# A change to a kernel

A Trainium2 kernel in Tile for eight cores. Each change is traced through the code before it is run; then its result is given, and at the end why.

## The inputs

From the reference program:

~~~python
kernel_name = 'mk_conv_attn_hybrid_d2_conv_nchw128_r4_6133c3'
~~~

The reference program's inputs, by name, type and shape, before any split over the cores:

~~~text
x: bfloat16 [16, 32, 56, 56]
L0_conv_w2: bfloat16 [32, 32, 1, 3]
L0_conv_p6w: bfloat16 [1, 32, 7, 1]
L0_conv_w7: bfloat16 [32, 1, 1, 5]
L0_conv_w8: bfloat16 [32, 1, 5, 5]
L0_conv_p9w: bfloat16 [1, 1, 7, 32]
L1_attn_Wq: bfloat16 [32, 32]
L1_attn_bq: bfloat16 [32]
L1_attn_Wk: bfloat16 [32, 32]
L1_attn_bk: bfloat16 [32]
L1_attn_Wv: bfloat16 [32, 32]
L1_attn_bv: bfloat16 [32]
L1_ffn_router_w: bfloat16 [32, 8]
L1_ffn_router_b: bfloat16 [8]
L1_ffn_expert_w: bfloat16 [8, 32, 32]
L1_ffn_expert_b: bfloat16 [8, 32]
~~~

## The kernel

This version passes the check below. Parts that the changes do not touch are left out, as marked.

~~~python
import ml_dtypes
import numpy as np
import concourse.bass as bass
import concourse.tile as tile
from concourse import mybir
AF = mybir.ActivationFunctionType
ALU = mybir.AluOpType
AX = mybir.AxisListType
BF = mybir.dt.bfloat16
F32 = mybir.dt.float32
I32 = mybir.dt.int32
C = 32
NB = 4
TB = 784
W = 56
R = 14
HALO = 4
PW = 68
XSW = 64
# ... lines 20 to 67 left out
def kernel(tc, ins, outs):
# ... lines 69 to 74 left out
    V, A, P_, PE, SY = nc.vector, nc.scalar, nc.gpsimd, nc.tensor, nc.sync
    from contextlib import ExitStack
    with ExitStack() as es:
        cp = es.enter_context(tc.sbuf_pool(name="cp", bufs=1))
        sp = es.enter_context(tc.sbuf_pool(name="sp", bufs=1))
# ... lines 80 to 86 stand in the diff
        def b3(ap):
            return ap.rearrange("p (b f) -> p b f", b=4)
        def bc(ap, n):
# ... lines 90 to 97 stand in the diff
        tb = sp.tile([128, 896], F32, name="tb")
        sqt = sp.tile([128, 28, 33], F32, name="sqt")
        def load_xr(s, engs):
# ... lines 101 to 111 stand in the diff
        A.activation(junk[:], one[:], AF.Exp)
        load_xr(0, [SY, SY, A, A])
        cst = cp.tile([128, cnp.shape[1]], BF, name="cst")
        (ID, CM, BM, I4, J4, D4, E0, GM, DEN, TIE, DI, CTR, AVG) = [cst[:, a:b] for a, b in offs]
# ... lines 116 to 118 left out
        A.dma_start(out=w2n[:], in_=ins["L0_conv_w2"].rearrange("o c h w -> o c (h w)"))
# ... lines 120 to 143 left out
        SY.dma_start(out=bcat[:, 40:296], in_=ins["L1_ffn_expert_b"].rearrange("e c -> (e c)").unsqueeze(0))
        SEL = cp.tile([32, 8, 128], BF, name="SEL")
# ... lines 146 to 154 stand in the diff
        P_.memset(T2[:, :, 58:60], 0.0)
        for h in range(2):
            xq = XS[64 * h:64 * h + 64]
            P_.memset(xq[:, :, 0:4 - 2 * h], 0.0)
            P_.memset(xq[:, :, 60 - 2 * h:XSW], 0.0)
        P_.memset(XS[:, 0:4, :], 0.0)
        P_.memset(XS[:, 58:XSW, :], 0.0)
        P_.memset(tb[:, 784:896], 0.0)
        V.memset(sqt[:, :, 32], 32e-5)
        KT = [sp.tile([128, 896], BF, name=f"KT{s}") for s in range(2)]
        KT2 = [sp.tile([32, 2, 64], BF, name=f"KT2{s}") for s in range(2)]
        TTA = [sp.tile([128, 2, 32], BF, name=f"TTA{s}") for s in range(2)]
        TT = [sp.tile([128, 28, 32], BF, name=f"TT{s}") for s in range(2)]
        TR = [sp.tile([128, 28, 32], F32, name=f"TR{s}") for s in range(2)]
        TBB = [sp.tile([128, 896], BF, name=f"TBB{s}") for s in range(2)]
        tlo = sp.tile([128, 896], BF, name="tlo")
        QR = [sp.tile([128, 7, 512], BF, name=f"QR{s}") for s in range(2)]
        QM = [sp.tile([128, 4, 64], BF, name=f"QM{s}") for s in range(2)]
        UB = [sp.tile([128, 896], BF, name=f"UB{s}") for s in range(2)]
# ... lines 174 to 179 left out
        def rsqrt(v, n, pre):
# ... lines 181 to 185 left out
            z = wk.tile([128, n], F32, name=pre + "rz")
            V.tensor_tensor(z[:], a[:], v, op=ALU.mult)
            w = wk.tile([128, n], F32, name=pre + "rw")
            V.scalar_tensor_tensor(w[:], z[:], -10.0 / 3.0, z[:], op0=ALU.add, op1=ALU.mult)
            o = wk.tile([128, n], F32, name=pre + "ro")
            V.scalar_tensor_tensor(o[:], w[:], 5.0, y, op0=ALU.add, op1=ALU.mult)
            return o[:]
        class Banks:
            def __init__(self, fast):
                self.fast, self.k, self.t, self.pre = fast, 0, None, []
# ... lines 196 to 219 stand in the diff
        def prep_a(bk):
            Kc["CMf"] = CMf = cp.tile([128, 128], F32, name="CMf")
            V.tensor_copy(CMf[:], CM)
        def prep_b(bk):
            w2r = cp.tile([32, 3, 4, 32], BF, name="w2r")
            V.tensor_copy(w2r[:], r3(w2n[:].rearrange("o c j -> o j c")))
            b = bk.get()
            for j in range(3):
                PE.matmul(b[:, 32 * j:32 * j + 32], w2r[:, j, :, :].rearrange("p a b -> p (a b)"), ID[0:32, 0:32],
# ... lines 229 to 232 left out
        def prep_c(bk):
# ... lines 234 to 244 left out
            P_.tensor_tensor(W7[:], r4(ID, 5), bc(wd4[:, 0:5], 128), op=ALU.mult)
# ... lines 246 to 250 left out
            for m in (4, 5, 6):
                P_.tensor_tensor(PM[:, m], r4(pm[:, 10 - m, :]), b3(BM), op=ALU.mult)
# ... lines 253 to 259 stand in the diff
            b1 = tl[:, 1, :]
            PE.matmul(b1[0:32, 0:32], wqk[:, 0:32], DI[0:32, 0:32], start=True, stop=False)
            PE.matmul(b1[0:32, 0:32], bqt[:], E0[0:1, 0:32], start=False, stop=True)
            PE.matmul(b1[0:32, 32:64], wqk[:, 0:32], DI[0:32, 32:64], start=True, stop=True)
            PE.matmul(b1[0:32, 64:128], wqk[:, 32:64], DI[0:32, :], start=True, stop=True)
            qkT = cp.tile([32, 128], F32, name="qkT")
# ... lines 266 to 272 stand in the diff
            Kc["bmf"] = bmf = cp.tile([128, 4], F32, name="bmf")
            V.tensor_copy(bmf[:], b3(BM)[:, :, 0])
            Kc["GB"] = GB = cp.tile([128, 4, 128], BF, name="GB")
            P_.tensor_tensor(GB[:], r4(Gf[:]), bc(bmf[:], 128), op=ALU.mult)
# ... lines 277 to 283 stand in the diff
            V.tensor_tensor(bs[:], bs[:], bs[:], op=ALU.mult)
            PE.matmul(b[0:1, 64:96], Kc["CTF1"][0:33, :], bs[:], start=True, stop=True)
            bsum = cp.tile([1, 2], F32, name="bsum")
            V.tensor_reduce(bsum[:, 0:1], b[0:1, 64:96], axis=AX.X, op=ALU.add)
# ... lines 288 to 292 left out
            V.tensor_reduce(rm[:], b0[:, 0:32], axis=AX.X, op=ALU.add)
# ... lines 294 to 301 left out
            V.tensor_tensor(wrt[:], b0[:, 32:40], TIE, op=ALU.add)
# ... lines 303 to 306 left out
            P_.tensor_tensor(Wl[:], Wr[:].rearrange("p a b -> p (a b)"), Wh[:], op=ALU.subtract)
            Kc["WE"] = WE = cp.tile([128, 8, 128], BF, name="WE")
            wec = cp.tile([128, 256], BF, name="wec")
            A.copy(wec[:], b0[:, 40:296])
# ... lines 311 to 323 stand in the diff
                else:
                    V.tensor_copy(o, i)
            st = wk.tile([128, 2, 6], F32, name="st")
            xin = xr[:, HALO:HALO + R, :].rearrange("p r w -> p (r w)")
            V.bn_stats(st[:, 0, :], xin[:, 0:392])
            V.bn_stats(st[:, 1, :], xin[:, 392:784])
            mv = wk.tile([128, 2], F32, name="mv")
            V.bn_aggr(mv[:], st[:].rearrange("p a b -> p (a b)"))
            V.scalar_tensor_tensor(mv[:, 1:2], mv[:, 0:1], mv[:, 0:1], mv[:, 1:2], op0=ALU.mult, op1=ALU.add)
            if first:
# ... lines 334 to 355 left out
            def stacked(h):
                o, i = XS[64 * h:64 * h + 64, 2:60, 4 - 2 * h:60 - 2 * h], xw[64 * h:64 * h + 64, 2:60, :]
                V.tensor_scalar(o, i, rs[64 * h:64 * h + 64], nb[64 * h:64 * h + 64], op0=ALU.mult, op1=ALU.add)
# ... lines 359 to 362 left out
            for r0 in (0, 2, 4, 6):
# ... lines 364 to 369 stand in the diff
                        f0 = rr * PW + 4 + 2 * (3 - g)
                        PE.transpose(b[0:124, o:o + 128], xgf[:, f0:f0 + 124], ID)
                cpy(GT[:, r0:r0 + nr, :, :].rearrange("p r g m -> p (r g m)"), b[0:124, 0:nr * 512], r0 in (2, 6))
                if r0 == 0 and first:
# ... lines 374 to 388 stand in the diff
                stacked(1)
            acc = wk.tile([128, 784], F32, name="acc")
            a3 = acc[:].rearrange("p (r w) -> p r w", w=W)
            def side(i):
                for kx in ((0, 1), (2, 3), (4,))[i]:
                    V.scalar_tensor_tensor(a3, T2[:, 3:17, kx:kx + W], Kc["wd4"][:, kx:kx + 1],
                                           xr[:, HALO:HALO + R, :] if kx == 0 else a3, op0=ALU.mult, op1=ALU.add)
            b = bk.get()
            k = 0
            for r in range(7):
                for q in range(4):
                    for z in range(4):
# ... lines 401 to 410 stand in the diff
            V.transpose(GG[:, 4:7, :].rearrange("p g a -> p (g a)"), GG[:, 0:3, :].rearrange("p g a -> p (g a)"))
            W10 = wk.tile([128, 7, 128], BF, name="W10")
            for m0, m1 in ((0, 4), (4, 7)):
# ... lines 414 to 443 stand in the diff
                    V.tensor_tensor(tbh, o, acc[:, 392 * h:392 * h + 392], op=ALU.add)
                P_.tensor_copy(TBh, tbh)
                if not first:
                    P_.tensor_tensor(tlo[:, 392 * h:392 * h + 392], tbh, TBh, op=ALU.subtract)
                yield "p", 1
            oo = []
            def conv_t8(h):
                o = bk.get()[:, 0:392]
                oo.append(o)
                for k in range(9):
                    for q in range(4):
# ... lines 455 to 463 stand in the diff
                yield from conv_t8(1)
                yield from conv_t2(1)
            def ln_a(gi):
                c0, c1 = GS[gi]
# ... lines 468 to 473 stand in the diff
                        PE.matmul(bb, tb[:, 128 * c:128 * c + 128], Kc["CTF"][:, 0:128], start=True, stop=True)
                    else:
                        PE.matmul(bb, TBB[s][:, 128 * c:128 * c + 128], CTR, start=True, stop=False)
                        PE.matmul(bb, tlo[:, 128 * c:128 * c + 128], CTR, start=False, stop=True)
                cen = b[:, 0:128 * nt].rearrange("p (g c) -> p g c", c=32)
                sg = sqt[:, 4 * c0:4 * c1, :]
                if first:
                    A.activation(sg[:, :, 0:32], cen, AF.Square)
                else:
                    V.tensor_copy(TR[s][:, 4 * c0:4 * c1, :], cen)
# ... lines 484 to 487 left out
            def ln_b(gi):
                c0, c1 = GS[gi]
                ng = 4 * (c1 - c0)
                var = wk.tile([128, ng], F32, name=f"var{gi}")
                V.tensor_reduce(var[:], sqt[:, 4 * c0:4 * c1, :], axis=AX.X, op=ALU.add)
                ys[gi] = y = rsqrt(var[:], ng, f"l{gi}")
                V.scalar_tensor_tensor(TT[s][:, 4 * c0:4 * c1, 1:32], cens[gi][:, :, 1:32], kf, bc(y, 31), op0=ALU.mult, op1=ALU.mult)
                yield "p", 1
            def ln_c(gi):
                c0, c1 = GS[gi]
                bT = bk.get().bitcast(BF)
                tt2 = TT[s][:].rearrange("p g c -> p (g c)")
# ... lines 500 to 505 stand in the diff
                ng = 4 * (c1 - c0)
                ff = wk.tile([128, ng], F32, name=f"ff{gi}")
                V.tensor_scalar(ff[:], ys[gi], kf, 1.0, op0=ALU.mult, op1=ALU.add)
                V.tensor_tensor(TR[s][:, 4 * c0:4 * c1, :], cens[gi], bc(ff[:], 32), op=ALU.mult)
                yield "p", 1
            def query(c):
                b = bk.get()
                n = CN[c]
# ... lines 514 to 565 stand in the diff
                for b in range(4):
                    for kq in range(4):
                        for hh, (k0, k1) in enumerate(((0, 512), (512, 784))):
                            t = bk.get()
                            PE.matmul(t[0:n, 0:k1 - k0], QR[s][32 * kq:32 * kq + 32, c, b * n:(b + 1) * n],
                                      KT[s][32 * kq:32 * kq + 32, k0:k1], start=True, stop=True)
                            V.tensor_reduce(mx[0:n, b, 2 * kq + hh:2 * kq + hh + 1], t[0:n, 0:k1 - k0], axis=AX.X, op=ALU.max)
                m4 = wk.tile([128, 4], F32, name="m4")
                V.tensor_reduce(m4[0:n], mx[0:n], axis=AX.X, op=ALU.max)
                ml = wk.tile([128, 4, 128], BF, name="ml")
                V.tensor_tensor(ml[0:n], r4(E0[0:n, :]), bc(m4[0:n], 128), op=ALU.mult)
                t = bk.get()
                for b in range(4):
                    PE.matmul(t[:, b * n:(b + 1) * n], ml[0:n, b, :], ID[0:n, 0:n], start=True, stop=True)
# ... lines 580 to 611 stand in the diff
        class Attention:
            def __init__(self, fill):
                self.fill, self.units, self.U, self.open, self.cnt = fill, [], {}, set(), {}
# ... lines 615 to 643 stand in the diff
                            for z in range(2):
                                PE.matmul(S[64 * z:64 * z + 64, j, :], KT2[s][:, z, :], QR[s][0:32, 2 * c + z, :], start=True, stop=True)
                        else:
                            i, q = kt // 4, kt % 4
# ... lines 648 to 660 stand in the diff
                    A.activation(Pt[:, 0:m], S[:, 0:m], AF.Exp)
# ... lines 662 to 676 stand in the diff
                    for j, (ty, c, kt) in enumerate(u["bl"]):
                        mov = lambda q: Pt[:, j, 128 * q:128 * q + 128]
                        if ty == "t":
                            parts = [(2 * c, TTA[s][:, 0, :]), (2 * c + 1, TTA[s][:, 1, :])]
# ... lines 681 to 725 stand in the diff
            m1 = wk.tile([128, 12], F32, name="m1", bufs=3)[:, 0:ng]
            V.tensor_reduce(m1, lg, axis=AX.X, op=ALU.max)
            d1 = wk.tile([128, 12, 8], F32, name="d1", bufs=3)[:, 0:ng]
            V.tensor_tensor(d1, lg, bc(m1, 8), op=ALU.subtract)
            d2 = wk.tile([128, 12, 8], F32, name="d2", bufs=3)[:, 0:ng]
            V.tensor_scalar(d2, d1, 0.0, -1e30, op0=ALU.is_ge, op1=ALU.mult)
            V.tensor_tensor(d2, d2, d1, op=ALU.add)
            m2 = wk.tile([128, 12], F32, name="m2", bufs=3)[:, 0:ng]
            V.tensor_reduce(m2, d2, axis=AX.X, op=ALU.max)
# ... lines 735 to 741 left out
            V.tensor_reduce(sm, ee, axis=AX.X, op=ALU.add)
            V.reciprocal(sm, sm)
            gt = wk.tile([128, 12, 8], BF, name="gt", bufs=3)[:, 0:ng]
            V.tensor_tensor(gt, ee, bc(sm, 8), op=ALU.mult)
            return gt.rearrange("p g e -> p (g e)")
        def ffn_hidden(s, c0, c1, ob, dq):
            k2 = fn[0] % 3
            fn[0] += 1
            nt = c1 - c0
# ... lines 751 to 757 stand in the diff
                          Wv[:].rearrange("p a b -> p (a b)"), start=True, stop=True)
            load[0] = 400
            bv = b[:, 0:136 * nt].rearrange("p (g z) -> p g z", z=34)
            rd = wk.tile([128, 12], F32, name="rd", bufs=3)[:, 0:ng]
            V.reciprocal(rd, bv[:, :, 32])
            cen = wk.tile([128, 12, 32], F32, name="hcen", bufs=3)[:, 0:ng]
            V.tensor_tensor(cen, bv[:, :, 0:32], bc(rd, 32), op=ALU.mult)
            mn = wk.tile([128, 12], F32, name="mn", bufs=3)[:, 0:ng]
# ... lines 766 to 769 left out
            TNb = wk.tile([128, 12, 32], BF, name="hTN", bufs=3)[:, 0:ng]
# ... lines 771 to 804 left out
            V.tensor_copy(gT[:, 0:128 * nt], b[0:32, 0:128 * nt])
            gd = gdr[k2]
            dq.dma_start(out=gd[:, 0:128 * nt], in_=gT[:, 0:128 * nt])
            Z = wk.tile([128, 8, 384], BF, name="Zh", bufs=2)
            for q in range(4):
                dq.dma_start(out=Z[32 * q:32 * q + 32, :, 0:nn],
                             in_=gd[8 * q:8 * q + 8, 0:nn].unsqueeze(0).to_broadcast([32, 8, nn]))
            yield "d", 4
            for h in range(2):
# ... lines 814 to 833 stand in the diff
            Wv, Wr, WE, IDF = Kc["Wv"], Kc["Wr"], Kc["WE"], Kc["IDF"]
            def wt(shape, dt, nm):
                t = wk.tile([128] + [4 * a if i == 0 else a for i, a in enumerate(shape)], dt, name="f" + nm)
                return t[:, 0:ng]
            cen = wt([1, 32], F32, "cen")
            b = bk.get()
            for d in range(nt):
                cc = c0 + d
                PE.matmul(b[:, 136 * d:136 * d + 136], UB[s][:, 128 * cc:128 * cc + 128], Wv[:].rearrange("p a b -> p (a b)"),
# ... lines 843 to 854 left out
            TNb = wt([1, 32], BF, "TNb")
# ... lines 856 to 886 left out
            for d in range(nt):
                n = CN[c0 + d]
                Z = wk.tile([128, 8, 128], BF, name="Z", bufs=2)
# ... lines 890 to 905 left out
        def store(s, rb, t0, n, eng):
            for q in range(4):
                dst = outv[s, :, :, TB * q + t0:TB * q + t0 + n].rearrange("r c t -> c r t")
                eng.dma_start(out=dst, in_=rb[32 * q:32 * q + 32, :, :])
        fsq = [sp.tile([128, 12, 33], F32, name=f"fsq{i}") for i in range(3)]
        FU = sp.tile([128, 4, 32], F32, name="FU")
        UH = [sp.tile([128, 12, 32], BF, name=f"UH{i}") for i in range(3)]
        UL = [sp.tile([128, 12, 32], BF, name=f"UL{i}") for i in range(3)]
        for i in range(3):
            P_.memset(fsq[i][:, :, 32], 32e-5)
            P_.memset(UH[i][:, :, 0], 1.0)
# ... lines 917 to 923 stand in the diff
            if tail:
                yield from ffn(s, c0, c1, obs[nm][:, o0:o0 + n], tail)
            else:
                yield from ffn_hidden(s, c0, c1, obs[nm][:, o0:o0 + n], q or SY)
        pro0 = prologue(0)
        while next(pro0)[0] != "split":
# ... lines 930 to 936 stand in the diff
        with tc.collective(replica_groups=[list(range(8))], shared_outs=[rbs[nm][:] for nm in obs], sems=len(obs)) as cc:
            recv = dict(zip(obs, cc.sems))
            def post(nm):
                cc.remote_dma_broadcast_einops(rbs[nm][:], obs[nm][:], remote_sem=recv[nm], repeat="R p f -> S p R f")
            def last(nm):
                yield "d", 3
                post(nm)
                yield "d", 1
            def seq(*gs):
                for g in gs:
                    yield from g
# ... lines 948 to 955 stand in the diff
                for _ in job(1, 5, 6, "1c", 0, True):
                    pass
            fill.drain()
# ... lines 959 to 965 stand in the diff
                              min_val=0, max_val=1, skip_runtime_bounds_check_because="is_gt gives 0 or 1")
        with tc.If(flag > 0, preferred_fallthrough_block=False):
            for s in range(2):
                load_xr(s, [P_] * 4)
                load_xw(s, [P_] * 4)
                for _ in prologue(s, True):
                    pass
                at = Attention(None)
                at.add(s, {})
                at.run()
# ... lines 976 to 982 stand in the diff
                    if fin is not None:
                        rb = rbs[nm]
                        with tc.collective(replica_groups=[list(range(8))], shared_outs=[rb[:]], sems=1) as cc:
                            cc.remote_dma_broadcast_einops(rb[:], obs[nm][:], remote_sem=cc.sems[0], repeat="R p f -> S p R f")
                            cc.wait_inc(cc.sems[0], 16, acquire=[rb[:]])
                        store(s, rb, fin[0], fin[1], P_)
~~~

## The check

Each version is built for the chip and then run in the instruction-level simulator with its race detector on. The run must end, and the outputs must be finite and agree with the reference within bounds. A version can fail by a data race, a semaphore race, a deadlock, NaN or inf, wrong values, a read of memory that it has not written, or a refusal by the build. The simulator fills memory that was never written with NaN and refuses most reads of bytes that still belong to an earlier tile. Tile gives a tile its slot at its first write; tiles of one tag take their slots in the order in which the code first writes them, while other ready work may be reordered; a deadlock over slots is found when the kernel is built.

## Change 1, to the kernel above

~~~diff
--- before.py
+++ after.py
@@ -80,7 +80,7 @@
         wk = es.enter_context(tc.sbuf_pool(name="wk", bufs=1))
         pp = es.enter_context(tc.sbuf_pool(name="pp", bufs=3))
         psS = es.enter_context(tc.psum_pool(name="psS", bufs=2))
-        psU = es.enter_context(tc.psum_pool(name="psU", bufs=1))
+        psU = es.enter_context(tc.psum_pool(name="psU", bufs=2))
         psM = es.enter_context(tc.psum_pool(name="psM", bufs=1))
         def r4(ap, n=4):
             return ap.unsqueeze(1).to_broadcast([ap.shape[0], n, ap.shape[1]])
@@ -90,8 +90,8 @@
             return ap.unsqueeze(2).to_broadcast([ap.shape[0], ap.shape[1], n])
         def r3(ap, n=4):
             return ap.unsqueeze(2).to_broadcast([ap.shape[0], ap.shape[1], n, ap.shape[2]])
-        xr = sp.tile([128, 22, W], BF, name="xr")
-        xw = sp.tile([128, XSW, W], BF, name="xw")
+        xrs = [sp.tile([128, 22, W], BF, name=f"xr{s}") for s in range(2)]
+        xws = [sp.tile([128, XSW, W], BF, name=f"xw{s}") for s in range(2)]
         XG = sp.tile([128, 22, PW], BF, name="XG")
         XS = sp.tile([128, XSW, XSW], BF, name="XS")
         T2 = sp.tile([128, 20, T2W], BF, name="T2")
@@ -101,11 +101,11 @@
             for b in (0, 1, 2, 3):
                 r0, r1 = max(0, 14 * b - HALO), min(56, 14 * b + R + HALO)
                 d0 = r0 - (14 * b - HALO)
-                engs[b].dma_start(out=xr[32 * b:32 * b + 32, d0:d0 + (r1 - r0), :], in_=x[s, :, r0:r1, :])
+                engs[b].dma_start(out=xrs[s][32 * b:32 * b + 32, d0:d0 + (r1 - r0), :], in_=x[s, :, r0:r1, :])
         def load_xw(s, engs):
             for q in range(4):
                 v = q % 2
-                engs[q].dma_start(out=xw[32 * q:32 * q + 32, 4 - 2 * v:60 - 2 * v, :], in_=x[s, :, :, :])
+                engs[q].dma_start(out=xws[s][32 * q:32 * q + 32, 4 - 2 * v:60 - 2 * v, :], in_=x[s, :, :, :])
         one = cp.tile([128, 1], F32, name="one")
         V.memset(one[:], 1.0)
         junk = cp.tile([128, 1], F32, name="junk")
@@ -146,9 +146,11 @@
         SY.dma_start(out=SEL[:], in_=sdram[:, :, :])
         for q in range(4):
             r0 = 58 if q % 2 else 2
-            P_.memset(xw[32 * q:32 * q + 32, r0:r0 + 2, :], 0.0)
-        P_.memset(xr[0:32, 0:HALO, :], 0.0)
-        P_.memset(xr[96:128, R + HALO:, :], 0.0)
+            for s in range(2):
+                P_.memset(xws[s][32 * q:32 * q + 32, r0:r0 + 2, :], 0.0)
+        for s in range(2):
+            P_.memset(xrs[s][0:32, 0:HALO, :], 0.0)
+            P_.memset(xrs[s][96:128, R + HALO:, :], 0.0)
         V.memset(XG[:, :, 0:4], 0.0)
         V.memset(XG[:, :, 60:PW], 0.0)
         P_.memset(T2[:, :, 0:2], 0.0)
@@ -196,24 +198,22 @@
             def get(self):
                 if self.pre:
                     return self.pre.pop(0)
-                if not self.fast:
-                    m = psM.tile([128, 512], F32, name="M")
-                    return m[:]
-                k = self.k % 7
+                k = self.k % self.fast if self.fast else 4 + bank[0]
                 self.k += 1
-                if k in (0, 3):
-                    self.t = psS.tile([128, 3, 512], F32, name="S3")
-                if k < 6:
-                    return self.t[:, k % 3, :]
-                m = psM.tile([128, 512], F32, name="M")
+                if k in (0, 2):
+                    self.t = psS.tile([128, 2, 512], F32, name="S2")
+                if k < 4:
+                    return self.t[:, k % 2, :]
+                m = psM.tile([128, 512], F32, name=f"M{k - 4}")
                 return m[:]
+        bank = [0]
         Kc = {}
         load = [0]
         Kc["W2"] = cp.tile([128, 3, 128], BF, name="W2")
         V.memset(Kc["W2"][:], 0.0)
         wz = cp.tile([128, 512], BF, name="wz")
         V.memset(wz[:], 0.0)
-        wps = psM.tile([128, 512], F32, name="M")
+        wps = psM.tile([128, 512], F32, name="M0")
         with tc.high_priority(offset=-100000):
             for _ in range(NWARM):
                 PE.matmul(wps[:, 0:256], wz[:, 0:128], wz[:, 0:256], start=True, stop=True)
@@ -253,7 +253,8 @@
             Kc["CTF"] = CTF = cp.tile([128, 128], F32, name="CTF")
             V.tensor_copy(CTF[:], CTR)
         def prep_d():
-            tl = psS.tile([128, 3, 512], F32, name="S3")
+            tl = psS.tile([128, 2, 512], F32, name="S2")
+            t2 = psM.tile([128, 512], F32, name="M0")
             b0 = tl[:, 0, :]
             PE.matmul(b0[:, 0:296], D4[0:32, :], wcat[:], start=True, stop=False)
             PE.matmul(b0[:, 0:296], E0[0:1, :], bcat[:], start=False, stop=True)
@@ -266,7 +267,7 @@
             V.tensor_copy(qkT[:], b1[0:32, 0:128])
             qT4 = cp.tile([32, 128], F32, name="qT4")
             V.tensor_copy(b3(qT4[:]), r4(qkT[:, 0:32]))
-            b = tl[:, 2, 0:128]
+            b = t2[:, 0:128]
             PE.matmul(b[:, 0:128], qT4[:], r4(qkT[:, 64:96]), start=True, stop=True)
             Gf = cp.tile([128, 128], F32, name="Gf")
             V.scalar_tensor_tensor(Gf[:], b[:, 0:128], float(1 / np.sqrt(32.0)), GM, op0=ALU.mult, op1=ALU.mult)
@@ -277,7 +278,7 @@
             qs = cp.tile([32, 33], F32, name="qs")
             V.tensor_scalar(qs[:, 0:32], qkT[:, 32:64], 8.0, None, op0=ALU.mult)
             V.tensor_scalar(qs[:, 32:33], qkT[:, 0:1], float(np.sqrt(2.0)), None, op0=ALU.mult)
-            b = tl[:, 2, 128:512]
+            b = t2[:, 128:512]
             PE.matmul(b[0:33, 0:32], qs[:], qkT[:, 96:128], start=True, stop=True)
             bs = cp.tile([33, 32], F32, name="bs")
             V.tensor_copy(bs[:], b[0:33, 0:32])
@@ -311,13 +312,16 @@
             P_.tensor_tensor(WE[:].rearrange("p e (a b) -> p e a b", a=4), r3(wec[:].rearrange("p (e c) -> p e c", e=8)),
                              b3(BM).unsqueeze(1).to_broadcast([128, 8, 4, 32]), op=ALU.mult)
         Kc["CTF1"] = one
+        ready = set()
         def prologue(s, safe=False):
             first = s == 0 and not safe
+            w7 = first
+            xr, xw = xrs[s], xws[s]
             if not first and not safe:
                 load_xr(s, [SY] * 4)
                 load_xw(s, [SY] * 4)
-                yield "P", 4
-            bk = Banks(first)
+                yield "p", 4
+            bk = Banks(6 if first else 0)
             def cpy(o, i, act):
                 if first and act:
                     A.copy(o, i)
@@ -364,6 +368,9 @@
                 b = bk.get().bitcast(BF)
                 nr = min(2, 7 - r0)
                 for r in range(nr):
+                    if r == 1:
+                        load[0] = 512
+                        yield "h", 1
                     for g in range(4):
                         o = (r * 4 + g) * 128
                         rr = HALO + 2 * (r0 + r)
@@ -374,15 +381,18 @@
                     prep_c(bk)
                 if r0 in (2, 4) and not first:
                     stacked(r0 // 2 - 1)
-                load[0] = 1000
+                load[0] = 512
                 yield "p", 1
             for i, (q0, q1) in enumerate(((0, 7), (7, 14), (14, 20))):
                 b = bk.get()
                 n = (q1 - q0) * W
                 for j in range(3):
                     PE.matmul(b[:, 0:n], W2[:, j, :], xg[:, 1 + q0:1 + q1, 3 + j:3 + j + W], start=j == 0, stop=j == 2)
+                    if j == 1:
+                        load[0] = 784
+                        yield "h", 1
                 (A.copy if first else V.tensor_copy)(T2[:, q0:q1, 2:2 + W], b[:, 0:n].rearrange("p (r w) -> p r w", w=W))
-                load[0] = 1000
+                load[0] = 392
                 yield "p", 1
             if first:
                 stacked(0)
@@ -401,10 +411,10 @@
                         PE.matmul(b[32 * z:32 * z + 32, 0:128], GT[:, r, 3, 32 * q:32 * q + 32], GT[:, r, :, 32 * q:32 * q + 32],
                                   start=k == 0, stop=k == 27)
                     k += 1
-                if r % 2:
-                    if not first:
+                if r < 6:
+                    if r % 2 and not first:
                         side(r // 2)
-                    load[0] = 700
+                    load[0] = 350
                     yield "h", 1
             GG = wk.tile([128, 7, 32], F32, name="GG")
             V.tensor_copy(GG[:, 0:4, :].rearrange("p g a -> p (g a)"), b[:, 0:128])
@@ -414,30 +424,34 @@
                 V.tensor_tensor(W10[:, m0:m1].rearrange("p k (a b) -> p k a b", a=4), r3(GG[:, m0:m1, :]), Kc["PM"][:, m0:m1], op=ALU.mult)
             if first:
                 prep_d()
-                X = psS.tile([128, 3, 512], F32, name="S3")
-                Y = psS.tile([128, 3, 512], F32, name="S3")
-                Mt = psM.tile([128, 512], F32, name="M")
-                bk.pre = [X[:, 0, :], X[:, 2, :], X[:, 1, :], Mt[:], Y[:, 0, :], Y[:, 1, :], Y[:, 2, :], Y[:, 0, :]]
-            load[0] = 1000
-            yield "p", 1
+                X = psS.tile([128, 2, 512], F32, name="S2")
+                Y = psS.tile([128, 2, 512], F32, name="S2")
+                Mt = psM.tile([128, 512], F32, name="M1")
+                bk.pre = [X[:, 0, :], Mt[:], X[:, 1, :], Y[:, 0, :], Y[:, 1, :]]
+            load[0] = 350
+            yield "p", 2
             cens, ys = [None, None], [None, None]
             GS = ((0, 3), (3, 7))
             kf = float(HC * np.sqrt(32.0))
             def conv_t2(h):
                 o = oo[h]
-                if first:
+                if w7:
                     for kx in range(5):
                         PE.matmul(o, Kc["W7"][:, kx, :], T2[:, 3 + 7 * h:10 + 7 * h, kx:kx + W], start=False, stop=False,
                                   skip_group_check=True)
+                        if kx in (1, 3):
+                            load[0] = 784
+                            yield "h", 1
                 for m in range(7):
                     ky = m if m < 4 else 10 - m
                     PE.matmul(o, W10[:, m, :], T2[:, ky + 7 * h:ky + 7 * h + 7, 2:2 + W], start=False, stop=m == 6,
                               skip_group_check=True)
-                    if m in (2, 4):
-                        load[0] = 1000
+                    if m in (1, 3, 5):
+                        load[0] = 784
                         yield "h", 1
+                load[0] = 392
                 tbh, TBh = tb[:, 392 * h:392 * h + 392], TBB[s][:, 392 * h:392 * h + 392]
-                if first:
+                if w7:
                     V.tensor_tensor(tbh.rearrange("p (r w) -> p r w", w=W), o.rearrange("p (r w) -> p r w", w=W),
                                     xr[:, HALO + 7 * h:HALO + 7 * h + 7, :], op=ALU.add)
                 else:
@@ -455,9 +469,11 @@
                         PE.matmul(o[32 * q:32 * q + 32], Kc["W8"][:, k, :],
                                   XS[:, 14 * q + 7 * h + 4 * (k // 3):14 * q + 7 * h + 4 * (k // 3) + 7, 4 * (k % 3):4 * (k % 3) + W],
                                   start=k == 0, stop=False, skip_group_check=True)
-                    if k % 3 == 2:
-                        load[0] = 1000
+                    if k % 2:
+                        load[0] = 500
                         yield "h", 1
+                load[0] = 250
+                yield "h", 1
             yield from conv_t8(0)
             if not first:
                 yield from conv_t2(0)
@@ -468,6 +484,7 @@
                 nt = c1 - c0
                 ng = 4 * nt
                 b = bk.get()
+                load[0] = 256 * nt
                 for c in range(c0, c1):
                     bb = b[:, 128 * (c - c0):128 * (c - c0) + 128]
                     if first:
@@ -500,6 +517,7 @@
                 for c in range(c0, c1):
                     PE.transpose(bT[:, 128 * (c - c0):128 * (c - c0) + 128], tt2[:, 128 * c:128 * c + 128], ID)
                 cpy(KT[s][:, 128 * c0:128 * c1], bT[:, 0:128 * (c1 - c0)], True)
+                load[0] = 512
                 yield "p", 1
             def ln_d(gi):
                 c0, c1 = GS[gi]
@@ -514,52 +532,61 @@
                 for q in range(4):
                     PE.matmul(b[:, q * n:(q + 1) * n], Kc["GB"][:, q, :], KT[s][:, 128 * c:128 * c + n], start=True, stop=True)
                 cpy(QR[s][:, c, 0:4 * n], b[:, 0:4 * n], c % 2 == 0)
-                load[0] = 1000
+                ready.add((s, "q", c))
+                load[0] = 4 * n
                 yield "p", 1
+            def d(g):
+                for _, w in g:
+                    yield "d", w
             if first:
                 yield from conv_t2(0)
                 yield from ln_a(0)
+                yield from ln_b(0)
+                yield from ln_c(0)
+                yield from query(0)
+                bk = Banks(0)
+                bk.pre = [Y[:, 0, :]]
+                first = False
+                yield "split", 0
+                yield from d(ln_d(0))
+                yield "p", 1
+                yield from query(1)
                 yield from conv_t8(1)
                 yield from conv_t2(1)
+                yield from query(2)
                 yield from ln_a(1)
-                yield from ln_b(0)
-                yield from ln_c(0)
-                for c in range(3):
-                    yield from query(c)
                 yield from ln_b(1)
-                yield from ln_d(0)
-                yield from ln_d(1)
-                bk = Banks(False)
-                first = False
-                yield "split", 0
+                yield from ln_c(1)
             else:
                 yield "p", 2
                 yield from ln_a(0)
                 yield from ln_a(1)
-                yield from (("d", w) for _, w in ln_b(0))
+                yield from d(ln_b(0))
                 yield from ln_b(1)
                 yield from ln_c(0)
-            yield from (("d", 1) for _ in ln_c(1))
+                yield from ln_c(1)
+                for c in (0, 1, 2):
+                    yield from query(c)
+                yield from d(ln_d(0))
+            ready.add((s, "k1"))
             for q in range(4):
                 V.tensor_copy(KT2[s][:, :, 16 * q:16 * q + 16], r4(KT[s][32 * q:32 * q + 32, 768:784], 2))
-            if s == 1 or safe:
-                yield from (("d", 1) for _ in ln_d(0))
-                yield from ln_d(1)
-            else:
-                yield "p", 1
+            yield from ln_d(1)
             b = bk.get().bitcast(BF)
             PE.transpose(b[:, 0:32], KT2[s][:].rearrange("p a b -> p (a b)"), ID[0:32, 0:32])
             V.tensor_copy(TTA[s][0:64, 0, :], b[0:64, 0:32])
             V.tensor_copy(TTA[s][64:128, 1, :], b[64:128, 0:32])
+            ready.add((s, "t"))
             yield "p", 1
-            for c in range(0 if s == 1 or safe else 3, 7):
-                yield from ((k, w if s == 1 or safe else 3) for k, w in query(c))
+            for c in range(3, 7):
+                yield from query(c)
             if safe:
                 guard(s)
             V.tensor_tensor(QM[s][:], r4(QR[s][:, 6, 0:64]), bc(Kc["bmf"][:], 64), op=ALU.mult)
+            ready.add((s, "m"))
             yield "d", 1
         def guard(s):
-            bk = Banks(False)
+            bk = Banks(0)
             for c in range(7):
                 n = CN[c]
                 mx = wk.tile([128, 4, 8], F32, name="mx")
@@ -580,32 +607,35 @@
                 V.tensor_tensor(QR[s][:, c, 0:4 * n], QR[s][:, c, 0:4 * n], t[:, 0:4 * n], op=ALU.subtract)
         class Fill:
             def __init__(self):
-                self.q, self.pe = [], False
+                self.q, self.lru = [], 0
             def add(self, g, wait=1):
-                self.q.append([g, "p", wait])
-            def advance(self, st):
-                try:
-                    st[1], st[2] = next(st[0])
-                except StopIteration:
-                    st[1] = "end"
-            def step(self, near=9):
-                self.pe = False
+                self.q.append([g, "p", wait, None])
+            def step(self):
                 load[0] = 0
-                act = self.q[0:3]
+                pe = False
+                act = self.q[0:4]
                 for st in act:
                     st[2] = max(0, st[2] - 1)
-                held = any(st[1] == "h" for st in act)
                 for st in act:
-                    if st[1] == "end" or st[2] > 0 or near <= 1 or (st[1] == "P" and near <= 4):
+                    if st[1] == "end" or st[2] > 0:
                         continue
-                    if st[1] == "d":
-                        self.advance(st)
-                    elif st[1] == "h" or (not held and not self.pe):
-                        self.advance(st)
-                        self.pe = True
-                        held = held or st[1] == "h"
-                while self.q and self.q[0][1] == "end":
-                    self.q.pop(0)
+                    if st[1] in ("p", "h"):
+                        if pe:
+                            continue
+                        if st[1] == "p":
+                            held = [t[3] for t in self.q if t[1] == "h"]
+                            free = [k for k in (self.lru, 1 - self.lru) if k not in held]
+                            if not free:
+                                continue
+                            st[3] = free[0]
+                            self.lru = 1 - st[3]
+                        pe = True
+                        bank[0] = st[3]
+                    try:
+                        st[1], st[2] = next(st[0])
+                    except StopIteration:
+                        st[1] = "end"
+                self.q = [st for st in self.q if st[1] != "end"]
             def drain(self):
                 while self.q:
                     self.step()
@@ -615,29 +645,28 @@
             def add(self, s, hooks):
                 def ks(c):
                     return [("k", c, kt) for kt in range(24)]
-                k0, k1 = ks(0), ks(1)
-                bl = k0[:12] + k1[:12] + k0[12:] + k1[12:] + [("t", 0, None)] + ks(2) + [("t", 1, None)] + ks(3) + [("t", 2, None)] + ks(4)
-                us = [dict(s=s, bl=bl[i:i + 3], hooks=hooks) for i in range(0, len(bl), 3)]
-                us += [dict(s=s, six=0, hooks=hooks), dict(s=s, six=1, hooks=hooks)]
-                bl = ks(5)
-                us += [dict(s=s, bl=bl[i:i + 3], hooks=hooks) for i in range(0, len(bl), 3)]
+                def t(c):
+                    return [("t", c, None)]
+                def pairs(bl):
+                    return [dict(s=s, bl=bl[i:i + 2], hooks=hooks) for i in range(0, len(bl), 2)]
+                k0, k1, k2, k4, k5 = ks(0), ks(1), ks(2), ks(4), ks(5)
+                bl = k0[:12] + k1[:12] + k2[:12] + t(0) + k0[12:] + k1[12:] + k2[12:16] + t(1) + k2[16:] + ks(3) + k4[:12] + t(2) + k4[12:]
+                us = pairs(bl) + pairs(k5[:12]) + [dict(s=s, six=0, hooks=hooks), dict(s=s, six=1, hooks=hooks)] + pairs(k5[12:])
                 us[0]["first"] = True
-                cnt = {}
                 for u in us:
+                    u["needs"] = nd = set()
+                    if "six" in u:
+                        nd |= {(s, "m"), (s, "k1"), (s, "t")}
                     for ty, c, kt in u.get("bl", []):
-                        for cc in ((2 * c, 2 * c + 1) if ty == "t" else (c,)):
-                            cnt[cc] = cnt.get(cc, 0) + 1
-                            if cnt[cc] == 25:
-                                u["out"] = True
-                    if u.get("six") == 1:
-                        u["out"] = True
+                        nd |= {(s, "t"), (s, "q", 2 * c), (s, "q", 2 * c + 1)} if ty == "t" else {(s, "q", c)} | ({(s, "k1")} if kt >= 12 else set())
                 self.units += us
             def qk(self, u):
                 s = u["s"]
-                u["S"] = S = psS.tile([128, 3, 512], F32, name="S3")
+                u["S"] = S = psS.tile([128, 2, 512], F32, name="S2")
                 if self.fill is not None and self.fill.q:
-                    for _ in range(2 if load[0] < 300 else 1 if load[0] < 700 else 0):
-                        PE.matmul(S[:, 0, :], wz[:, 0:128], wz[:], start=True, stop=True)
+                    n = 512 - load[0]
+                    if n >= 128:
+                        PE.matmul(S[:, 0, 0:n], wz[:, 0:128], wz[:, 0:n], start=True, stop=True)
                 if "six" not in u:
                     for j, (ty, c, kt) in enumerate(u["bl"]):
                         if ty == "t":
@@ -648,13 +677,16 @@
                             PE.matmul(S[:, j, :], KT[s][32 * q:32 * q + 32, 128 * i:128 * i + 128], QR[s][32 * q:32 * q + 32, c, :],
                                       start=True, stop=True)
                 elif u["six"] == 0:
-                    for i in range(6):
+                    for i in range(4):
                         PE.matmul(S[:, i // 2, 256 * (i % 2):256 * (i % 2) + 256], KT[s][:, 128 * i:128 * i + 128],
                                   QM[s][:].rearrange("p a b -> p (a b)"), start=True, stop=True)
                 else:
-                    PE.matmul(S[0:64, 0, 0:64], KT2[s][:, 0, :], QR[s][0:32, 6, 0:64], start=True, stop=True)
+                    for i in (4, 5):
+                        PE.matmul(S[:, 0, 256 * (i % 2):256 * (i % 2) + 256], KT[s][:, 128 * i:128 * i + 128],
+                                  QM[s][:].rearrange("p a b -> p (a b)"), start=True, stop=True)
+                    PE.matmul(S[0:64, 1, 0:64], KT2[s][:, 0, :], QR[s][0:32, 6, 0:64], start=True, stop=True)
             def act(self, u):
-                u["P"] = Pt = pp.tile([128, 3, 512], BF, name="P3")
+                u["P"] = Pt = pp.tile([128, 2, 512], BF, name="P3")
                 S = u.pop("S")
                 if "six" not in u:
                     m = len(u["bl"])
@@ -662,15 +694,16 @@
                 elif u["six"] == 0:
                     A.activation(Pt[:], S[:], AF.Exp)
                 else:
-                    A.activation(Pt[0:64, 0, 0:64], S[0:64, 0, 0:64], AF.Exp)
+                    A.activation(Pt[:, 0, :], S[:, 0, :], AF.Exp)
+                    A.activation(Pt[0:64, 1, 0:64], S[0:64, 1, 0:64], AF.Exp)
             def pv(self, u):
                 s, Pt = u["s"], u["P"]
                 if "first" in u:
-                    self.U[s] = psU.tile([128, 512], F32, name="U")
-                U = self.U[s]
-                def mm(lhsT, mov, slot, n, start, last):
+                    self.U[s] = [psU.tile([128, 512], F32, name="U") for _ in range(2)]
+                def mm(lhsT, mov, c, n, start, last):
+                    U = self.U[s][c % 2]
                     for q in range(4):
-                        PE.matmul(U[32 * q:32 * q + 32, slot * 128:slot * 128 + n], lhsT, mov(q),
+                        PE.matmul(U[32 * q:32 * q + 32, c // 2 * 128:c // 2 * 128 + n], lhsT, mov(q),
                                   start=start, stop=last, skip_group_check=True)
                 done = []
                 if "six" not in u:
@@ -681,45 +714,49 @@
                         else:
                             parts = [(c, TT[s][:, kt, :])]
                         for cc, lhsT in parts:
-                            grp = (s, cc // 4)
+                            grp = (s, cc % 2)
                             st = grp not in self.open
                             self.open.add(grp)
                             self.cnt[s, cc] = self.cnt.get((s, cc), 0) + 1
                             full = self.cnt[s, cc] == 25
-                            mm(lhsT, mov, cc % 4, 128, st, full)
+                            mm(lhsT, mov, cc, 128, st, full)
                             if full:
-                                V.tensor_copy(UB[s][:, 128 * cc:128 * (cc + 1)], U[:, 128 * (cc % 4):128 * (cc % 4 + 1)])
+                                V.tensor_copy(UB[s][:, 128 * cc:128 * (cc + 1)], self.U[s][cc % 2][:, 128 * (cc // 2):128 * (cc // 2 + 1)])
                                 done.append(cc)
                 elif u["six"] == 0:
-                    for kt in range(24):
+                    for kt in range(16):
                         i, kq = kt // 4, kt % 4
                         mm(TT[s][:, kt, :], lambda q: Pt[:, i // 2, 256 * (i % 2) + 64 * kq + 16 * q:256 * (i % 2) + 64 * kq + 16 * q + 16],
-                           2, 16, False, False)
+                           6, 16, False, False)
                 else:
-                    mm(TTA[s][0:64, 0, :], lambda q: Pt[0:64, 0, 16 * q:16 * q + 16], 2, 16, False, True)
-                    V.tensor_copy(UB[s][:, 768:784], U[:, 256:272])
+                    for kt in range(16, 24):
+                        i, kq = kt // 4, kt % 4
+                        mm(TT[s][:, kt, :], lambda q: Pt[:, 0, 256 * (i % 2) + 64 * kq + 16 * q:256 * (i % 2) + 64 * kq + 16 * q + 16],
+                           6, 16, False, False)
+                    mm(TTA[s][0:64, 0, :], lambda q: Pt[0:64, 1, 16 * q:16 * q + 16], 6, 16, False, True)
+                    V.tensor_copy(UB[s][:, 768:784], self.U[s][0][:, 384:400])
                     done.append(6)
                 for c in done:
                     if c in u["hooks"]:
                         u["hooks"][c]()
             def run(self):
                 us, n = self.units, len(self.units)
+                def qk(u):
+                    while self.fill is not None and not u["needs"] <= ready:
+                        self.fill.step()
+                    self.qk(u)
                 for u in us[0:2]:
-                    self.qk(u)
+                    qk(u)
                     self.act(u)
                 for i, u in enumerate(us):
                     nx = us[i + 2] if i + 2 < n else None
                     if nx is not None:
-                        if "first" in nx and self.fill is not None:
-                            while self.fill.q and self.fill.q[0][0] in need:
-                                self.fill.step()
-                        self.qk(nx)
+                        qk(nx)
                     self.pv(u)
                     if self.fill is not None:
-                        self.fill.step(next((j - i for j in range(i + 1, min(n, i + 9)) if us[j].get("out")), 9))
+                        self.fill.step()
                     if nx is not None:
                         self.act(nx)
-        need = []
         gdr = [nc.dram_tensor(f"gates{i}", [32, 384], BF) for i in range(3)]
         fn = [0]
         def route(lg, ng):
@@ -751,7 +788,7 @@
             ng = 4 * nt
             nn = sum(CN[c0:c1])
             Wv, WE, Wh, Wl = Kc["Wv"], Kc["WE"], Kc["Wh"], Kc["Wl"]
-            bk = Banks(False)
+            bk = Banks(0)
             b = bk.get()
             for d in range(nt):
                 PE.matmul(b[:, 136 * d:136 * d + 136], UB[s][:, 128 * (c0 + d):128 * (c0 + d) + 128],
@@ -814,20 +851,25 @@
                 V.tensor_tensor(Z[:, 4 * h:4 * h + 4, 0:nn], Z[:, 4 * h:4 * h + 4, 0:nn], r4(UT2[:, 0:nn]), op=ALU.mult)
                 yield ("d", 1) if h == 0 else ("p", 1)
             b = bk.get()
+            bo = b[:, 0:nn]
+            PE.matmul(bo, AVG, TBB[s][:, 128 * c0:128 * c0 + nn], start=True, stop=False)
             for d in range(nt):
                 n = CN[c0 + d]
-                bo = b[:, 128 * d:128 * d + n]
-                PE.matmul(bo, TNb[0:n, 4 * d:4 * d + 4, :].rearrange("p q c -> p (q c)"), ID[0:n, 0:n], start=True, stop=False)
-                PE.matmul(bo, AVG, TBB[s][:, 128 * (c0 + d):128 * (c0 + d) + n], start=False, stop=False)
-                for e in range(8):
-                    PE.matmul(bo, WE[:, e, :], Z[:, e, 128 * d:128 * d + n], start=False, stop=e == 7)
-                load[0] = 1000
-                if d < nt - 1:
+                PE.matmul(b[:, 128 * d:128 * d + n], TNb[0:n, 4 * d:4 * d + 4, :].rearrange("p q c -> p (q c)"), ID[0:n, 0:n],
+                          start=False, stop=False)
+            k = 1.0
+            for e in range(8):
+                if nn * (k + 1) > 800:
+                    load[0] = 512
                     yield "h", 1
+                    k = 0
+                PE.matmul(bo, WE[:, e, :], Z[:, e, 0:nn], start=False, stop=e == 7)
+                k += 1
+            load[0] = 512
             V.tensor_copy(ob, b[:, 0:nn])
             yield "d", 1
         def ffn(s, c0, c1, ob, tail=False):
-            bk = Banks(tail)
+            bk = Banks(4 if tail else 0)
             nt = c1 - c0
             ng = 4 * nt
             pre = "f"
@@ -917,7 +959,7 @@
             P_.memset(UL[i][:, :, 0], 0.0)
         P_.memset(FU[:, :, 0], 1.0)
         obs = {"0a": sp.tile([128, 384], BF, name="ob0a"), "0b": sp.tile([128, 400], BF, name="ob0b"),
-               "1a": sp.tile([128, 512], BF, name="ob1a"), "1b": sp.tile([128, 128], BF, name="ob1b"),
+               "1a": sp.tile([128, 384], BF, name="ob1a"), "1b": sp.tile([128, 256], BF, name="ob1b"),
                "1c": sp.tile([128, 144], BF, name="ob1c")}
         def job(s, c0, c1, nm, o0, tail=False, q=None):
             n = sum(CN[c0:c1])
@@ -930,7 +972,6 @@
             pass
         fill = Fill()
         pro1 = prologue(1)
-        need.append(pro1)
         fill.add(pro0)
         fill.add(pro1)
         rbs = {nm: sp.tile([128, 8, obs[nm].shape[1]], BF, name="rb" + nm) for nm in obs}
@@ -948,8 +989,8 @@
             at = Attention(fill)
             at.add(0, {2: lambda: fill.add(seq(job(0, 0, 3, "0a", 0), last("0a"))), 6: lambda: fill.add(job(0, 6, 7, "0b", 384)),
                        5: lambda: fill.add(seq(job(0, 3, 6, "0b", 0), last("0b")))})
-            at.add(1, {1: lambda: fill.add(job(1, 0, 2, "1a", 0)), 3: lambda: fill.add(seq(job(1, 2, 4, "1a", 256), last("1a"))),
-                       4: lambda: fill.add(seq(job(1, 4, 5, "1b", 0), last("1b"))), 6: lambda: fill.add(job(1, 6, 7, "1c", 128))})
+            at.add(1, {2: lambda: fill.add(seq(job(1, 0, 3, "1a", 0), last("1a"))), 3: lambda: fill.add(job(1, 3, 4, "1b", 0)),
+                       4: lambda: fill.add(seq(job(1, 4, 5, "1b", 128), last("1b"))), 6: lambda: fill.add(job(1, 6, 7, "1c", 128))})
             with tc.manual_schedule(engines={mybir.EngineType.PE, mybir.EngineType.Activation, mybir.EngineType.DVE, mybir.EngineType.Pool}):
                 at.run()
             with tc.high_priority(offset=2000):
@@ -959,7 +1000,7 @@
             post("1c")
             for nm in obs:
                 cc.wait_inc(recv[nm], 16, acquire=[rbs[nm][:]])
-        for nm, (s, t0, n) in {"0a": (0, 0, 384), "0b": (0, 384, 400), "1a": (1, 0, 512), "1b": (1, 512, 128), "1c": (1, 640, 144)}.items():
+        for nm, (s, t0, n) in {"0a": (0, 0, 384), "0b": (0, 384, 400), "1a": (1, 0, 384), "1b": (1, 384, 256), "1c": (1, 640, 144)}.items():
             store(s, rbs[nm], t0, n, SY)
         flag = nc.values_load(Kc["flag"][0:1, 0:1], engines=[mybir.EngineType.PE, mybir.EngineType.DVE, mybir.EngineType.Activation,
                                                             mybir.EngineType.Pool],
@@ -976,7 +1017,7 @@
                 if s == 0:
                     jobs = [(0, 3, "0a", 0, (0, 384)), (6, 7, "0b", 384, None), (3, 6, "0b", 0, (384, 400))]
                 else:
-                    jobs = [(0, 2, "1a", 0, None), (2, 4, "1a", 256, (0, 512)), (4, 5, "1b", 0, (512, 128)), (6, 7, "1c", 128, None), (5, 6, "1c", 0, (640, 144))]
+                    jobs = [(0, 3, "1a", 0, (0, 384)), (3, 4, "1b", 0, None), (4, 5, "1b", 128, (384, 256)), (6, 7, "1c", 128, None), (5, 6, "1c", 0, (640, 144))]
                 for c0, c1, nm, o0, fin in jobs:
                     for _ in job(s, c0, c1, nm, o0, q=P_):
                         pass
~~~

### Trace

1. Hunks in the diff's order.
   - psU bufs goes 1→2.
   - `xr`/`xw` become per-sample lists `xrs`/`xws`, with loads and memsets following.
   - `Banks.get` takes a modulus or the global `bank[0]`. psS tag S3 (3 banks) becomes S2 (2 banks). psM gets tags M0 and M1.
   - `prep_d` moves its third region to `t2` (M0).
   - The prologue gains `ready`, `w7`, finer yields, `bk.pre` of five entries, an earlier split, and a second `bk.pre`.
   - `Fill` tracks a bank per job.
   - Attention uses pairs of blocks, `needs` sets, two U tiles and `six` split 4+2.
   - `ffn_hidden` issues AVG first over all `nn` columns. The tail uses `Banks(4)`.
   - ob1a/ob1b, the jobs and the stores are resized to 384/256.

2. PSUM total. psS is 2 × 2 banks = 4, psU is 2 × 1 = 2, and psM with M0 and M1 at bufs=1 is 2. The sum is 8, the number of banks the Trainium skill's PSUM page gives. Before, it was 6+1+1 = 8. That the S3 variables (`tl`, `X`, `Y`, `S`) shared one tag follows from that same sum, since separate tags would not have fitted. S2 is therefore likewise one tag with two slots.

3. SBUF. The second `xr` adds 22·56·2 = 2464 B and the second `xw` 64·56·2 = 7168 B per partition. P3 gives back 3·1024 = 3072 B. The obs columns stay at 640 for 1a+1b. Net growth is about 6.5 KB. The total cannot be formed from the printed lines, so this stays a small open risk.

4. New input tiles. Are all bytes of `xws[1]` written before a read? The memset loop covers `r0:r0 + 2` for each q and both s. `load_xw` writes rows 4-2v to 60-2v, so q even has rows 2–59 and q odd has rows 2–59 (2–57 loaded, 58–59 zeroed). `stacked` reads `2:60`. The read range is covered by those two writers.

5. `Banks.get` by hand with fast=6. k=0 makes an S2 tile, k=1 takes its second bank, k=2 makes another, k=3 its second, k=4 is M0, k=5 is M1. With fast=0, `4 + bank[0]` gives M0 or M1. With fast=4, k stays in 0–3. The index `k % 2` fits the two-bank tile.

6. Consumption of `bk.pre = [X[:, 0, :], Mt[:], X[:, 1, :], Y[:, 0, :], Y[:, 1, :]]` for sample 0. `conv_t8(0)` pops X0, `conv_t2(0)` calls no get, `ln_a(0)` pops Mt, `ln_c(0)` pops X1 and `query(0)` pops Y0. X takes one S2 slot at its first write and Y takes the other. Then `bk = Banks(0)`, `bk.pre = [Y[:, 0, :]]`, and `yield "split", 0`.

7. What touches Y after the split? `ln_d(0)` has no get. Next comes `yield from query(1)`, whose `b = bk.get()` pops Y[:, 0, :] again, because `query` reads `bk` from the enclosing prologue. Its four matmuls write Y and `cpy` reads it. These instructions are emitted only when `pro0` is advanced again. The driver loop `while next(pro0)[0] != "split"` stops before them, and afterwards `pro0` only sits in `fill`.

8. When is `fill` first stepped? The printed lines between `fill.add(pro0)` and `at.run()` contain no step. In `run`, `for u in us[0:2]: qk(u)` steps only while `u["needs"]` is not within `ready`. Unit 0 is (k,0,0),(k,0,1) and unit 1 is (k,0,2),(k,0,3). Both have needs {(0,"q",0)}, since kt is below 12. `query(0)` already ran `ready.add((s, "q", c))` with c=0 before the split. So zero steps occur for units 0 and 1. For i=0, `nx` is unit 2 with the same needs, so again no step. Only after `self.pv(u)` does the first `self.fill.step()` run.

9. Slots for those S tiles. Unit 0's S is first written in `self.qk`. X's accessors all lie before the split, ending with the `ln_c(0)` copy, so X's slot comes free and unit 0 takes it. Unit 1's S needs the next slot: either Y's or unit 0's. Tile frees a slot after all accessors of its tile, and Y's accessors include `query(1)`, which the code writes after units 0, 1 and 2.

10. Could unit 1 reuse unit 0's slot and leave Y alone? Unit 0's S is read by `A.activation(Pt[:], ...)` or the `m` form in `self.act(u)`, emitted before unit 1's qk. That slot can come free, so units 1 and 2 might both pass through it in turn: unit 1 after act of 0, unit 2 after act of 1. This softens step 9: it is a stall if any free slot is accepted, and a cycle if slots rotate. The order of emission settles how far the soft reading reaches. qk(2) precedes pv(0) and step 1, and act(1) precedes qk(2), so a free-pool choice could get past unit 2.

11. Which reading holds? Slots are said to come from a free pool, with first writes in code order. Under a free pool, X's slot serves units 0, 1, 2 and on, until `query(1)` runs from a fill step and Y is released. PE order then is qk0, qk1 (waits for act0), qk2 (waits for act1), pv0, step, and `query(1)` follows. Act1 needs only qk1. No edge in that order points backwards. A rotating choice gives qk1 waiting on Y, whose last matmul is later on PE inside `tc.manual_schedule`, which is a cycle. The printed lines do not show the allocator's choice, though the free-pool description favours no cycle.

12. Mt (M1) is read as `cens[0]` by `ln_d(0)`. The first step gives pro0 the free bank 0 and runs `ln_d(0)`, before any get of M1. pro1 is skipped that step because `pe` is set. No M1 first write precedes that read.

13. Bank holding. A job in "h" keeps `st[3]` and is listed in `held`; a "p" job picks another bank or skips. At most two "h" jobs exist, and each can advance since "h" needs no free bank. After a "p" the conv tile has been read: `conv_t8` ends in "h" and `conv_t2` yields "p" only after `tbh` is formed. `yield "h", 1` closing `conv_t8` keeps the accumulator's bank until then.

14. `needs` loops. Units with kt ≥ 12 need (s,"k1"), added after `ln_c(1)`. "t" needs TTA plus q 2c and 2c+1. `six` needs (s,"m"). All are added by pro0/pro1, which sit at the head of `fill.q`, so stepping reaches them.

15. PV counts. The list has 12+12+12+1+12+12+4+1+8+24+12+1+12 = 123 blocks, so the last pair has one and `m = len(u["bl"])` covers it. Each chunk gets 24 k blocks and one t part, 25. Group (s, cc % 2) starts once per bank and quadrant; later chunks use other columns, where cleared bits overwrite, as the Trainium skill's PSUM page describes. Chunk 6 uses slot 3, columns 384–400, matching `self.U[s][0][:, 384:400]`.

16. `six`: unit 0 fills i=0..3 over both banks and reads kt 0–15. Unit 1 fills i=4,5 in bank 0 and 64×64 in bank 1, and act reads exactly those. `ffn_hidden`: the start=True AVG covers `nn` columns, then the others add. Job 3–6 writes ob0b at 0–384 and 6–7 at 384–400. 1b gets 128+128 and its store takes 256.

17. Weighing. All data paths checked close. The serious place is Y: a psS tile with an accessor emitted after three S tiles of the same two-slot tag in fixed PE order. If unit 1 is bound to Y's slot, the build finds a cycle; only recycling X's slot through units 0–2 avoids it. Two slots meeting a tile held past later allocations makes deadlock the leading failure, though the free-pool description leaves a pass somewhat likelier. SBUF growth ranks second. The forecast is a pass, with Y's reuse by `query(1)` as the riskiest access, closed by act(0) and act(1) preceding the next qk.

Verdict before the run: it passes the check (chance of passing: 56 in 100).

### Result

The version read memory that it had not written, or went out of bounds.

~~~text
concourse.bass_interp.WorkerFailure: Worker process crashed during simulation: 1 (exit code 1), 2 (exit code 1), 3 (exit code 1), 4 (exit code 1), 5 (exit code 1), 6 (exit code 1), 7 (exit code 1), 8 (exit code 1)
Worker 1 raised RuntimeError: Attempt to read data for sbuf tensor tlo_203 (id: 39) accessed memory that's partially uninitialized
(The other workers' errors are in this exception's `raised`, and on stderr.)
~~~

## Trying a fix

All eight workers crash, and worker 1 reports a read of `tlo` (printed name `tlo_203`, id 39) that is partly unwritten. In sample 0, `conv_t2(0)` runs while `first` is true, so `if not first` skips `tlo[:, 0:392]`. The change then sets `first = False` at the earlier split. `conv_t2(1)` therefore writes only columns 392 to 783, and `ln_a(1)` takes the `TBB`/`tlo` branch. Its chunk 3 reads columns 384 to 511, so 384 to 391 have no writer. Before, sample 0 ran both `ln_a` calls with `first` true, on `tb`. The repair must give all of group 1 a complete source. Writing both `tlo` halves would do, but it rests on left-out lines for the padding of `tlo` and `TBB[0]`. `tb` has both halves written and its padding zeroed in printed lines, so `w7`, kept for sample 0 across the split, selects it. The other post-split choices print no second such gap.

~~~diff
--- before.py
+++ after.py
@@ -488,5 +488,5 @@
                 for c in range(c0, c1):
                     bb = b[:, 128 * (c - c0):128 * (c - c0) + 128]
-                    if first:
+                    if w7:
                         PE.matmul(bb, tb[:, 128 * c:128 * c + 128], Kc["CTF"][:, 0:128], start=True, stop=True)
                     else:
~~~

Sample 0 no longer reads `tlo`; sample 1 and the safe path keep `w7` false and write both halves first. `tb` is shared, but `pro0` holds the PE turn from `query(1)` through the matmuls of `ln_a(1)`, so `pro1` has not emitted its `tb` writes. No tile or bank is added. The remaining risk is a second fault hidden behind this early stop, in the left-out end of `ln_a` or in the new attention units. A pass is likelier. Chance of passing: 80 in 100.

The patched version passed the check.

The run confirms that with `w7` in `ln_a` sample 0 no longer needs `tlo`, and it found no second fault; the patched version was not run on a chip. The message prints the error of worker 1 alone and names no columns: that the other seven report the same read is not printed, and columns 384 to 391 come from the code. The patch cures the fault. It gives up the `TBB`/`tlo` pair for sample 0's second group, which reads `tb` as before the change. Sample 0's remaining `tlo` write has no reader in the printed lines now; writing `tlo` for both halves is another place to mend.

## Why change 1 failed

The rule that decides the case comes from the check: bytes that nothing has written may not be read as an operand of an ordinary matmul, as `tlo` is here. Before the change the order of the code protected these lines: `yield from ln_a(1)` stood ahead of `first = False`, so sample 0 took `Kc["CTF"]` on `tb` in both groups.

A chip would be harmed too, since the code multiplies whatever those bytes hold into the centred values of eight positions per band, which feed the keys.

The trace in hindsight. Step 17's "All data paths checked close" is false: no step followed `tlo`. Step 6 listed `ln_a(0)`, and steps 7 and 12 went on with `query(1)` and `ln_d(0)`, but `yield from ln_a(1)`, now after the split, was not taken through its branch. No step asked what the earlier `first = False` changes besides the banks. The printed `if first:` and `else` in `ln_a`, set beside `if not first:` in `conv_t2`, were enough to ask it.

Steps 9 to 11 raised a deadlock over `Y`, and step 17 ranked it as the leading failure. The patched version keeps those lines and passes, and the failing version too was built and reached simulation, so no such cycle exists. Step 17's "units 0–2" is also too short: the first fill step runs `ln_d(0)`, the second only reaches `yield "p", 1`, and the third runs `query(1)`, so the S tiles of units 3 and 4 come before it too. The recount in step 15 (123 blocks) holds.

To carry over. When a mode flag is flipped earlier, or a consumer is moved past the flip, list each buffer that only one mode writes and compare the producer's ranges with the consumer's. Halves of 392 and tiles of 128 do not share a boundary.
